# A change to a kernel

A Trainium2 kernel in raw Bass. Each change is traced through the code before it is run; then its result is given, and at the end why.

## The inputs

From the reference program:

~~~python
kernel_name = 'mk_metaformer_d1_conv_nhwc128_r4_08b6ea'
~~~

The reference program's inputs, by name, type and shape:

~~~text
x: float32 [1, 128, 128, 32]
L0_conv_Z_mask_row: float32 [1, 128, 128]
L0_conv_ln1_w: float32 [32]
L0_conv_ln1_b: float32 [32]
L0_conv_lrp_w: float32 [64, 32]
L0_conv_lrp_b: float32 [64]
L0_conv_gate_w: float32 [64, 32]
L0_conv_gate_b: float32 [64]
L0_conv_og_w: float32 [32, 32]
L0_conv_og_b: float32 [32]
L0_conv_ln2_w: float32 [32]
L0_conv_ln2_b: float32 [32]
L0_conv_op_w: float32 [32, 32]
L0_conv_out_bias: float32 [32]
L0_ffn_router_w: float32 [32, 8]
L0_ffn_router_b: float32 [8]
L0_ffn_expert_w: float32 [8, 32, 32]
L0_ffn_expert_b: float32 [8, 32]
~~~

## The kernel

This version passes the check below. Parts that the changes do not touch are left out, as marked.

~~~python
from contextlib import ExitStack
import concourse.bass as bass
from concourse import mybir
P = 128
N = 128
C = 32
E = 8
R = P // C
F1 = 4 * C
G = 8
JG = N // G
W = JG * C
CH = JG // R
WARM = 11
PARTS = 3
KW = R * PARTS * E
PIECES = [(0, 1), (1, 1), (2, 2), (4, 2), (6, 2)]
LN_C_EPS = 1e-6
LN_EPS = 1e-5
ALU = mybir.AluOpType
ACT = mybir.ActivationFunctionType
F32 = mybir.dt.float32
BF16 = mybir.dt.bfloat16
AX_X = mybir.AxisListType.X
EARLY = [("w1", R * F1), ("b1", F1), ("ln1_w", 1), ("ln1_b", 1), ("centre", P), ("mean", P), ("ident", P)]
LATE = [("mask", N), ("w4", R * 2 * C), ("router", R * E), ("expert", 2 * C), ("expert_b", 2 * C), ("ln2_w", 1), ("ln2_b", 1),
        ("og_b", R * C), ("out_b", C), ("router_b", E), ("part", PARTS), ("sel", 2 * R * P), ("prio", E)]
def columns(parts):
    at, out = 0, {}
    for name, width in parts:
        out[name] = (at, width)
        at += width
    return out, at
def bass_metaformer(nc, x_k, x_i, early, late, out):
    ecol, EW = columns(EARLY)
    lcol, LW = columns(LATE)
    with ExitStack() as ctx:
        def sb(name, width, dt=F32):
            return ctx.enter_context(nc.sbuf_tensor(name, [P, width], dt))
        def sem(name):
            return ctx.enter_context(nc.semaphore(name))
        def grid(ap, inner=C):
            return ap.rearrange("p (j c) -> p j c", c=inner)
        ps = ctx.enter_context(nc.psum_tensor("ps", [P, 8, 512], F32))
        xk = sb("xk", N * C)
        xi = sb("xi", N * C)
        lr = sb("lr", 2 * C * N)
        tri = sb("tri", N * C)
        triF = sb("triF", N * C)
# ... lines 50 to 57 left out
        gates = sb("gates", 4 * W)
        sq = sb("sq", 2 * W)
        stats = sb("stats", 4 * N)
        nmean, ssum, std, rstd = (stats[:, n * N:(n + 1) * N] for n in range(4))
# ... lines 62 to 67 left out
        w1 = sb("w1m", R * F1)
# ... lines 69 to 83 left out
        def ecp(name):
            a, w = ecol[name]
            return early_sb[:, a:a + w]
        def lcp(name):
            a, w = lcol[name]
            return late_sb[:, a:a + w]
        ident = ecp("ident")
        mask = lcp("mask")
# ... lines 92 to 100 left out
        s_sum = sem("sum_ready")
        s_cent = [sem(f"centred{n}") for n in range(len(PIECES))]
        s_sq = sem("squares_ready")
        s_var = sem("variance_ready")
        s_std = sem("std_ready")
        s_lnb = sem("shift_ready")
        s_brow = sem("bias_row_ready")
        s_w1 = sem("w1_ready")
# ... lines 109 to 112 left out
        s_gate = sem("gate_ready")
        s_gm = sem("masked_gate_ready")
        s_lr = sem("lr_ready")
# ... lines 116 to 122 left out
        s_q4 = sem("tri_squares_ready")
        s_v4 = sem("tri_sums_ready")
        s_w4 = sem("w4_ready")
        s_go = sem("gate_and_update_ready")
        s_gs = sem("out_gate_ready")
# ... lines 128 to 135 left out
        s_l5 = sem("logits_ready")
        s_v5 = sem("x1_sums_ready")
        s_cand, s_rank, s_diff, s_prob, s_rem, s_part = (
            [sem(f"{name}{n}") for n in range(2)] for name in
            ("candidates_marked", "candidates_ranked", "logit_difference_ready", "probabilities_ready",
             "remainder_ready", "part_ready"))
        s_rstd1 = sem("mixer_rstd_ready")
        s_var5 = sem("x1_variance_ready")
        s_std5 = sem("x1_std_ready")
        s_xh = sem("xhat_ready")
        s_turned = sem("turned_for_experts")
        s_turns = sem("turns_copied")
        s_xr = [[sem(f"replicated{slot}_{r}") for r in range(R)] for slot in range(2)]
        s_wc = sem("spread_weights_copied")
        s_pp = sem("pool_products_ready")
# ... lines 151 to 157 left out
        s_rstd = sem("rstd_ready")
        block = ctx.enter_context(nc.Block())
        SPREAD = [2, 3, 6, 7]
        def prod(slot, n):
            return (tri, triF)[slot][:, n * W:(n + 1) * W]
        POOL_N = [0, 4]
        VECTOR_N = [n for n in range(2 * R) if n not in POOL_N]
        VECTOR_UP_TO = [sum(n <= 2 * r + 1 for n in VECTOR_N) for r in range(R)]
        POOL_UP_TO = [sum(n <= 2 * r + 1 for n in POOL_N) for r in range(R)]
        def xrep(g, r, groups=1):
            at = (2 * r + g % 2) * W
            return (xi, x1)[g // 2 % 2][:, at:at + groups * W]
        def replicated(g):
            return 16 * R * (g // 4 + 1)
        xF = ring
        TURNS = [("x", 0), ("x", 1), ("x", 2), ("x", 3), ("w", 0), ("w", 1), ("w", 2), ("w", 3),
                 ("x", 4), ("x", 5), ("x", 6), ("x", 7), ("w", 4), ("w", 5), ("w", 6), ("w", 7)]
        def turns_up_to(kind, g):
            return TURNS.index((kind, g)) + 1
        def w3part(n, part):
            return w3[:, :].rearrange("p (h j n e) -> p h j n e", h=2, n=PARTS, e=E)[:, n, :, part, :]
        yF = sq
        result_T = x1c
        ident_b = sb("ident_b", P, BF16)
        def wait(eng, semaphore, value):
            if not isinstance(value, int) or value > 0:
                eng.wait_ge(semaphore, value)
        def groups(eng, body):
            body(0, 0)
            body(1, 1)
            with eng.Fori(1, G // 2) as turn:
                body(turn * 2, 0)
                body(turn * 2 + 1, 1)
        def ahead(eng, first, then):
            first(0, 0)
            first(1, 1)
            then(0, 0)
            first(2, 0)
            then(1, 1)
            with eng.Fori(1, G // 2 - 1) as turn:
                first(turn * 2 + 1, 1)
                then(turn * 2, 0)
                first(turn * 2 + 2, 0)
                then(turn * 2 + 1, 1)
            first(G - 1, 1)
            then(G - 2, 0)
            then(G - 1, 1)
        def far_ahead(eng, first, then):
            for g in range(2):
                first(g + 2, g)
                then(g, g)
            with eng.Fori(1, G // 2 - 1) as turn:
                for n in range(2):
                    first(turn * 2 + (n + 2), n)
                    then(turn * 2 + n, n)
            then(G - 2, 0)
            then(G - 1, 1)
        def between(eng, start, before, first, after):
            start()
            with eng.Fori(1, G // 2 - 1) as turn:
                for n in range(2):
                    before(turn * 2 + n, n)
                    first(turn * 2 + (n + 1), 1 - n)
                    after(turn * 2 + n, n)
            before(G - 2, 0)
            first(G - 1, 1)
            after(G - 2, 0)
            before(G - 1, 1)
            after(G - 1, 1)
        HN = N // 2
        X1_LAG = 2
        def piece(tile, n, inner=1):
            g, count = PIECES[n]
            return tile[:, g * JG * inner:(g + count) * JG * inner]
        def squares(n):
            return gates[:, (n % 2) * 2 * W:(n % 2) * 2 * W + PIECES[n][1] * W]
        def per_token(tile, n):
            return piece(tile, n).unsqueeze(2).broadcast_to([P, PIECES[n][1] * JG, C])
        def half(slot, p):
            b = 4 * slot + 2 * p
            return ps[:, b:b + 2, :].rearrange("p b (r f) -> p (b r) f", f=F1)
        @block.sync
        def _(sp):
            for n in range(len(PIECES)):
                sp.dma_start(piece(xk, n, C), piece(x_k, n, C)).then_inc(s_xk[n], 16)
                if n == 0:
                    sp.dma_start(early_sb[:, :], early).then_inc(s_early, 16)
            sp.dma_start(late_sb[:, :], late).then_inc(s_late, 16)
            sp.dma_start(xi[:, :], x_i).then_inc(s_xi, 16)
            for g in range(0, G, 2):
                sp.wait_ge(s_turns, turns_up_to("x", g + 1))
                for r in range(R):
                    if g >= 4:
                        sp.wait_ge(s_pr, len(VECTOR_N) * (g - 3) + VECTOR_UP_TO[r])
                        sp.wait_ge(s_pp, len(POOL_N) * (g - 3) + POOL_UP_TO[r])
                    to = xrep(g, r, groups=2)
                    for e in range(R):
                        sp.dma_start(to[C * e:C * e + C, :], xF[C * r:C * r + C, g % 4 * W:(g % 4 + 2) * W])\
                            .then_inc(s_xr[g // 2 % 2][r], 16)
            def store(g, slot):
                sp.wait_ge(s_o, g + 1)
                sp.dma_start(out[:, bass.ds(g * W, W)], result_T[:, bass.ds(g * W, W)]).then_inc(s_out, 16)
            groups(sp, store)
            sp.wait_ge(s_out, 16 * G)
        @block.gpsimd
        def _(pool):
            pool.memset(ones_b[:, :], 1.0).then_inc(s_ones, 1)
            pool.memset(warm[:, :], 1.0).then_inc(s_ones, 1)
            for n in range(1, len(PIECES)):
                pool.wait_ge(s_mean, n)
                v = grid(piece(xk, n, C))
                pool.tensor_tensor(v, v, per_token(nmean, n), ALU.add).then_inc(s_cent[n], 1)
            pool.wait_ge(s_late, 16)
            pool.tensor_scalar(w4in[:, :], lcp("w4"), lcp("ln2_w"), None, ALU.mult).then_inc(s_p2, 1)
            pool.tensor_copy(lnb2[:, :], lcp("ln2_b").broadcast_to([P, P])).then_inc(s_p2, 1)
            def masked(g, slot):
                for p in range(2):
                    pool.wait_ge(s_gate, 2 * g + (p + 1))
                    v = grid(gates[:, (2 * slot + p) * W:(2 * slot + p + 1) * W], 2 * C)
                    m = mask[:, bass.ds(g * JG + 8 * p, 8)].unsqueeze(2).broadcast_to([P, 8, 2 * C])
                    pool.tensor_tensor(v, v, m, ALU.mult).then_inc(s_gm, 1)
            groups(pool, masked)
            pool.wait_ge(s_xi, 16)
            pool.wait_ge(s_trs, 4)
            pool.wait_ge(s_trd, 4)
            def residual(g, slot):
                pool.tensor_tensor(xi[:, bass.ds(g * W, W)], xi[:, bass.ds(g * W, W)],
                                   tri[:, bass.ds(g * W, W)], ALU.add).then_inc(s_res, 1)
            groups(pool, residual)
            def shifted(g, slot):
                pool.wait_ge(s_u1, g + 1)
                v = grid(sq[:, slot * W:(slot + 1) * W])
                pool.tensor_tensor(v, v, cb[:, :].unsqueeze(1).broadcast_to([P, JG, C]), ALU.add)\
                    .then_inc(s_u2, 1)
            groups(pool, shifted)
            def rank(n, at):
                v = grid(tk[at][:, n * HN * E:(n + 1) * HN * E], E)
                pool.wait_ge(s_cand[n], at // 2 + 1)
                pool.tensor_tensor(v, v, lcp("prio").unsqueeze(1).broadcast_to([P, HN, E]),
                                   ALU.mult).then_inc(s_rank[n], 1)
            def xhat(g):
                v = grid(x1c[:, g * W:(g + 1) * W])
                pool.tensor_tensor(v, v, rstd[:, g * JG:(g + 1) * JG].unsqueeze(2).broadcast_to([P, JG, C]),
                                   ALU.mult).then_inc(s_xh, 1)
            for n in range(2):
                pool.wait_ge(s_rstd, n + 1)
                xhat(4 * n)
                xhat(4 * n + 1)
                rank(n, 0)
                xhat(4 * n + 2)
                rank(n, 2)
                xhat(4 * n + 3)
            for g in range(G):
                wait(pool, s_y, g - 1)
                for a, n in enumerate(POOL_N):
                    pool.wait_ge(s_wc, len(POOL_N) * g + (a + 1))
                    pool.wait_ge(s_xr[g // 2 % 2][n // 2], replicated(g))
                    pool.tensor_tensor(prod(g % 2, n), wcopy[:, a * W:(a + 1) * W], xrep(g, n // 2),
                                       ALU.mult).then_inc(s_pp, 1)
        @block.scalar
        def _(act):
            def square_piece(n):
                act.wait_ge(s_cent[n], 1)
                wait(act, s_sum, n - 1)
                act.activation(squares(n), piece(xk, n, C), ACT.Square).then_inc(s_sq, 1)
            def root_piece(n):
                act.wait_ge(s_var, n + 1)
                act.activation(piece(std, n), piece(ssum, n), ACT.Sqrt).then_inc(s_std, 1)
            def root(n, ready, done, count):
                act.wait_ge(ready, count)
                act.activation(std[:, n * HN:(n + 1) * HN], ssum[:, n * HN:(n + 1) * HN], ACT.Sqrt).then_inc(done, 1)
            def evacuate(g, slot):
                act.wait_ge(s_tp, g + 1)
                act.activation(fring[:, slot * W:(slot + 1) * W], ps[:, 4 * slot, :], ACT.Copy, bias=1.0).then_inc(s_xT, 1)
            act.wait_ge(s_ones, 1)
            act.activation(pair[:, 0:1], ones_b[:, 0:1], ACT.Sqrt)
            square_piece(0)
            act.wait_ge(s_early, 16)
            act.activation(w1in[:, :], ecp("w1"), ACT.Identity, scale=ecp("ln1_w")).then_inc(s_lnb, 1)
            act.activation(lnb[:, :], ecp("mean"), ACT.Identity, scale=ecp("ln1_b")).then_inc(s_lnb, 1)
            root_piece(0)
            square_piece(1)
            evacuate(0, 0)
            root_piece(1)
            square_piece(2)
            evacuate(1, 1)
            square_piece(3)
            root_piece(2)
            square_piece(4)
            root_piece(3)
            root_piece(4)
            def gate(p):
                def body(g, slot):
                    act.wait_ge(s_proj, 2 * g + (p + 1))
                    act.activation(grid(gates[:, (2 * slot + p) * W:(2 * slot + p + 1) * W], 2 * C),
                                   half(slot, p)[:, :, 0:2 * C], ACT.Sigmoid).then_inc(s_gate, 1)
                return body
            def start():
                gate(0)(0, 0)
                gate(1)(0, 0)
                gate(0)(1, 1)
                evacuate(2, 0)
                gate(1)(1, 1)
            between(act, start, gate(0), evacuate, gate(1))
            for b in range(0, 8, 2):
                act.wait_ge(s_tri, b + 1)
                act.activation(grid(tri[:, :])[:, :, 4 * b:4 * b + 4].rearrange("p j c -> p c j"),
                               ps[:, b, :].rearrange("p (c j) -> p c j", c=4), ACT.Copy).then_inc(s_trs, 1)
            def triF_copy(g, slot):
                act.wait_ge(s_t4, g + 1)
                act.activation(triF[:, bass.ds(g * W, W)], ps[:, slot, :], ACT.Copy).then_inc(s_f4, 1)
            def square4(g, slot):
                act.wait_ge(s_c4, g + 1)
                wait(act, s_v4, g - 1)
                act.activation(gates[:, slot * W:(slot + 1) * W], ps[:, 2 + slot, :], ACT.Square).then_inc(s_q4, 1)
            ahead(act, triF_copy, square4)
            for n in range(2):
                root(n, s_var, s_std, len(PIECES) + 1 + n)
            def out_gate(g, slot):
                act.wait_ge(s_go, g + 1)
                wait(act, s_u3, g - 1)
                act.activation(grid(gates[:, slot * W:(slot + 1) * W]),
                               grid(ps[:, 4 + 2 * slot, :]),
                               ACT.Sigmoid).then_inc(s_gs, 1)
            def x1F_copy(g, slot):
                act.wait_ge(s_t5, g + 1)
                act.activation(x1F[:, g * W:(g + 1) * W], ps[:, slot, :], ACT.Copy).then_inc(s_f5, 1)
            rc = ps[:, 2:4, 0:2 * R * (C + E)].rearrange("p b (j f) -> p b j f", f=C + E)
            def square5(g, slot):
                act.wait_ge(s_c5, g + 1)
                act.activation(x1c[:, g * W:(g + 1) * W].rearrange("p (b j c) -> p b j c", b=2, c=C),
                               rc[:, :, :, 0:C], ACT.Copy).then_inc(s_l5, 1)
                act.activation(logit[:, g * JG * E:(g + 1) * JG * E].rearrange("p (b j c) -> p b j c", b=2, c=E),
                               rc[:, :, :, C:C + E], ACT.Copy).then_inc(s_l5, 1)
                wait(act, s_v5, g - 1)
                act.activation(gates[:, (2 + slot) * W:(3 + slot) * W].rearrange("p (b j c) -> p b j c", b=2, c=C),
                               rc[:, :, :, 0:C], ACT.Square).then_inc(s_q5, 1)
            for t in range(G + X1_LAG + 1):
                if t < G:
                    out_gate(t, t % 2)
                if t == G:
                    root(0, s_var5, s_std5, 1)
                if X1_LAG <= t < G + X1_LAG:
                    x1F_copy(t - X1_LAG, (t - X1_LAG) % 2)
                if t > X1_LAG:
                    square5(t - X1_LAG - 1, (t - X1_LAG - 1) % 2)
            def probabilities(n):
                lo, hi = n * HN, (n + 1) * HN
                act.wait_ge(s_diff[n], 1)
                act.activation(pair[:, 2 * N + lo:2 * N + hi], pair[:, N + lo:N + hi], ACT.Sigmoid,
                               scale=-1.0).then_inc(s_prob[n], 1)
                act.activation(pair[:, 3 * N + lo:3 * N + hi], pair[:, N + lo:N + hi], ACT.Sigmoid)\
                   .then_inc(s_prob[n], 1)
            def round_part(n, part):
                act.wait_ge(s_rem[n], part + 1)
                act.activation(w3part(n, part), grid(tk[0][:, n * HN * E:(n + 1) * HN * E], E),
                               ACT.Copy).then_inc(s_part[n], 1)
            def turn_copy(kind, g):
                t = turns_up_to(kind, g)
                act.wait_ge(s_turned, t)
                bank = ps[:, (t - 1) % 2, :]
                if kind == "w":
                    act.activation(w3F[0:KW, g * W:(g + 1) * W], bank[0:KW, 0:W // 2].bitcast(BF16),
                                   ACT.Copy).then_inc(s_turns, 1)
                    return
                if g >= 4:
                    for r in range(R):
                        act.wait_ge(s_xr[g // 2 % 2][r], replicated(g - 4))
                act.activation(xF[:, g % 4 * W:(g % 4 + 1) * W], bank, ACT.Copy, bias=1.0).then_inc(s_turns, 1)
            def weights_copy(g, a):
                act.wait_ge(s_wb, 8 * g + (POOL_N[a] + 1))
                wait(act, s_pp, len(POOL_N) * g + (a + 1 - len(POOL_N)))
                act.activation(wcopy[:, a * W:(a + 1) * W], ps[:, SPREAD[POOL_N[a] % 4], :], ACT.Copy).then_inc(s_wc, 1)
            def result(g, slot):
                act.wait_ge(s_bk, g + 1)
                act.activation(result_T[:, bass.ds(g * W, W)], ps[:, 4 + slot, :], ACT.Copy).then_inc(s_o, 1)
            def step(g, slot):
                for a in range(len(POOL_N)):
                    weights_copy(g, a)
                result(g - 2, slot)
            turn_copy("x", 0)
            turn_copy("x", 1)
            root(1, s_var5, s_std5, 2)
            turn_copy("x", 2)
            turn_copy("x", 3)
            probabilities(0)
            round_part(0, 0)
            round_part(0, 1)
            probabilities(1)
# ... lines 447 to 473 left out
        def _(pe):
# ... lines 475 to 478 left out
            pe.matmul(ps[:, 7, :], lnb[:, :], ecp("w1"), start=True, stop=False)
            pe.matmul(ps[:, 7, :], centre, w1in[:, :], start=False, stop=True).then_inc(s_brow, 1)
            def turn_x(g, slot):
                pe.wait_ge(s_xs, g + 1)
                wait(pe, s_lr, 2 * g - 3)
                for q in range(CH):
                    t = pe.transpose(ps[:, 4 * slot, q * P:(q + 1) * P],
                                     ering[:, slot * W + q * P:slot * W + (q + 1) * P], ident)
                t.then_inc(s_tp, 1)
            def project(p):
                def body(g, slot):
                    if p == 0:
                        pe.wait_ge(s_xT, g + 1)
                    else:
                        wait(pe, s_lr, 2 * g - 2)
                    for q in range(2 * p, 2 * p + 2):
                        m = pe.matmul(ps[:, 4 * slot + q, :], fring[:, slot * W + q * P:slot * W + (q + 1) * P],
                                      w1[:, :], start=True, stop=True)
                    m.then_inc(s_proj, 1)
                return body
            def start():
                turn_x(0, 0)
                pe.wait_ge(s_w1, 1)
                project(0)(0, 0)
                turn_x(1, 1)
                project(1)(0, 0)
                project(0)(1, 1)
                project(1)(1, 1)
                turn_x(2, 0)
            between(pe, start, project(0), turn_x, project(1))
            pe.wait_ge(s_p2, 2)
            pe.wait_ge(s_lr, 2 * G - 2)
            pe.matmul(ps[:, 3, 0:R * 2 * C], lnb2[:, :], lcp("w4"), start=True, stop=True).then_inc(s_brow, 1)
            pe.matmul(ps[:, 3, R * 2 * C:2 * R * 2 * C], centre, w4in[:, :], start=True, stop=True).then_inc(s_brow, 1)
            pe.matmul(ps[:, 2, 0:R * E], centre, lcp("router"), start=True, stop=True).then_inc(s_brow, 1)
            pe.matmul(ps[:, 2, R * E:R * E + 2 * C], centre, lcp("expert"), start=True, stop=True).then_inc(s_brow, 1)
            pe.wait_ge(s_lr, 2 * G)
            for c in range(C):
                if c == 8:
# ... lines 518 to 522 left out
            def turn_tri(g):
                for q in range(CH):
                    t = pe.transpose(ps[:, g % 2, q * P:(q + 1) * P], tri[:, g * W + q * P:g * W + (q + 1) * P], ident)
                t.then_inc(s_t4, 1)
            def centre_tri(g):
                pe.wait_ge(s_f4, g + 1)
                if g >= 2:
                    pe.wait_ge(s_q4, g - 1)
                for q in range(CH):
                    m = pe.matmul(ps[:, 2 + g % 2, q * P:(q + 1) * P], triF[:, g * W + q * P:g * W + (q + 1) * P],
                                  centre, start=True, stop=True)
                m.then_inc(s_c4, 1)
# ... lines 535 to 556 left out
            def turn_x1(g):
                pe.wait_ge(s_x1, g + 1)
                for q in range(CH):
                    t = pe.transpose(ps[:, g % 2, q * P:(q + 1) * P], x1[:, g * W + q * P:g * W + (q + 1) * P], ident)
                t.then_inc(s_t5, 1)
            def centre_x1(g):
                pe.wait_ge(s_f5, g + 1)
                wait(pe, s_q5, g)
                if g == 0:
                    pe.wait_ge(s_q4, G)
                for q in range(CH):
                    m = pe.matmul(ps[:, 2 + q // 2, (q % 2) * R * (C + E):(q % 2 + 1) * R * (C + E)],
                                  x1F[:, g * W + q * P:g * W + (q + 1) * P], rcm[:, :], start=True, stop=True)
                m.then_inc(s_c5, 1)
# ... lines 571 to 595 left out
            def used_before(numbers, n):
                if n >= 4:
                    return sum(m <= n - 4 for m in numbers)
                return sum(m <= n + 4 for m in numbers) - len(numbers)
            def spread(g, slot, r):
                for h in range(2):
                    n = 2 * r + h
                    if (n + 4) % 8 in POOL_N:
                        wait(pe, s_wc, len(POOL_N) * g + used_before(POOL_N, n))
                    else:
                        wait(pe, s_pr, len(VECTOR_N) * g + used_before(VECTOR_N, n))
                    pe.matmul(ps[:, SPREAD[n % 4], :], selb[0:KW, n * P:(n + 1) * P],
                              w3F[0:KW, bass.ds(g * W, W)], start=True, stop=True).then_inc(s_wb, 1)
            def sum_experts(g, slot, h):
                if h == 0:
                    wait(pe, s_o, g - 1)
                    pe.wait_ge(s_pr, len(VECTOR_N) * (g + 1))
                    pe.wait_ge(s_pp, len(POOL_N) * (g + 1))
                for r in range(R):
                    m = pe.matmul(ps[C * r:C * r + C, 4 + slot, :], wexp[:, h * C:(h + 1) * C],
                                  prod(slot, 2 * r + h), start=(h == 0), stop=(h == 1))
                if h == 1:
                    m.then_inc(s_y, 1)
            def turn_back(g, slot):
                pe.wait_ge(s_yf, g + 1)
                for q in range(CH):
                    t = pe.transpose(ps[:, 4 + slot, q * P:(q + 1) * P],
                                     yF[:, slot * W + q * P:slot * W + (q + 1) * P], ident)
                t.then_inc(s_bk, 1)
            def step(g, slot, sums, backs):
                spread(g, slot, 0)
                spread(g, slot, 1)
                if sums:
                    sum_experts(g - 1, 1 - slot, 0)
                spread(g, slot, 2)
                if sums:
                    sum_experts(g - 1, 1 - slot, 1)
                spread(g, slot, 3)
                if backs:
                    turn_back(g - 2, slot)
# ... lines 636 to 648 left out
            step(3, 1, True, True)
            pe.wait_ge(s_turns, len(TURNS))
            with pe.Fori(2, G // 2) as turn:
                for n in range(2):
# ... lines 653 to 658 left out
        def _(dve):
            steps = [0]
            def link(ins):
                steps[0] += 1
                ins.then_inc(s_dve, 1)
                dve.wait_ge(s_dve, steps[0])
            def over(small, n, inner):
                return small.unsqueeze(2).broadcast_to([P, n, inner])
            def split_selected(value, other, part, to):
                sel = lcp("part")
                link(dve.tensor_copy(part, value))
# ... lines 670 to 676 left out
                link(dve.scalar_tensor_tensor(out=to, in0=part, scalar=sel[:, 2:3], in1=other,
                                              op0=ALU.mult, op1=ALU.add))
            def sum_piece(n):
                dve.wait_ge(s_xk[n], 16)
                link(dve.tensor_reduce(piece(ssum, n), grid(piece(xk, n, C)), AX_X, ALU.add))
                if n == 0:
                    v = grid(piece(xk, 0, C))
                    dve.scalar_tensor_tensor(out=v, in0=per_token(ssum, 0), scalar=-1.0 / C, in1=v,
                                             op0=ALU.mult, op1=ALU.add).then_inc(s_cent[0], 1)
                else:
                    dve.tensor_scalar(piece(nmean, n), piece(ssum, n), -1.0 / C, None, ALU.mult).then_inc(s_mean, 1)
            def sum_squares(n):
                dve.wait_ge(s_sq, n + 1)
                dve.tensor_reduce(piece(ssum, n), grid(squares(n)), AX_X, ALU.add).then_inc(s_sum, 1)
                dve.wait_ge(s_sum, n + 1)
                dve.tensor_scalar(piece(ssum, n), piece(ssum, n), (1.0 + LN_EPS) / C, LN_C_EPS * LN_EPS,
                                  ALU.mult, ALU.add).then_inc(s_var, 1)
            def normalise_piece(n):
                dve.wait_ge(s_std, n + 1)
                dve.reciprocal(piece(rstd, n), piece(std, n)).then_inc(s_rstd1, 1)
            def variance(n, done):
                dve.tensor_scalar(half_of(ssum, n), half_of(ssum, n), 1.0 / C, LN_EPS, ALU.mult, ALU.add)\
                   .then_inc(done, 1)
            def half_of(stat, n):
                return stat[:, n * HN:(n + 1) * HN]
            def normaliser(n, ready, count, done):
                dve.wait_ge(ready, count)
                dve.reciprocal(half_of(rstd, n), half_of(std, n)).then_inc(done, 1)
                dve.wait_ge(done, count)
            def scaled(g, slot):
                wait(dve, s_tp, g - 1)
                dve.tensor_tensor(grid(ering[:, slot * W:(slot + 1) * W]), grid(xk[:, :])[:, bass.ds(g * JG, JG), :],
                                  over(rstd[:, bass.ds(g * JG, JG)], JG, C), ALU.mult).then_inc(s_xs, 1)
            def gated(g, slot):
                for p in range(2):
                    dve.wait_ge(s_gm, 2 * g + (p + 1))
                    dve.tensor_tensor(lr[:, :].rearrange("p (f i) -> p i f", i=N)[:, bass.ds(g * JG + 8 * p, 8), :],
                                      half(slot, p)[:, :, 2 * C:4 * C],
                                      grid(gates[:, (2 * slot + p) * W:(2 * slot + p + 1) * W], 2 * C),
                                      ALU.mult).then_inc(s_lr, 1)
            sum_piece(0)
            sum_squares(0)
            sum_piece(1)
            normalise_piece(0)
            dve.wait_ge(s_rstd1, 1)
            scaled(0, 0)
            dve.wait_ge(s_brow, 1)
            dve.scalar_tensor_tensor(out=w1[:, :].rearrange("p (r f) -> p r f", f=F1),
                                     in0=ecp("b1").unsqueeze(1).broadcast_to([P, R, F1]), scalar=1.0 / P,
                                     in1=ps[:, 7, :].rearrange("p (r f) -> p r f", f=F1),
                                     op0=ALU.mult, op1=ALU.add).then_inc(s_w1, 1)
            sum_piece(2)
            sum_squares(1)
            sum_piece(3)
            normalise_piece(1)
            dve.wait_ge(s_rstd1, 2)
            scaled(1, 1)
            sum_squares(2)
            sum_piece(4)
            sum_squares(3)
            normalise_piece(2)
            sum_squares(4)
            normalise_piece(3)
            normalise_piece(4)
            dve.wait_ge(s_rstd1, len(PIECES))
            far_ahead(dve, scaled, gated)
            dve.wait_ge(s_brow, 5)
            rv = rcm[:, :].rearrange("p (r f) -> p r f", f=C + E)
            dve.tensor_copy(w4[:, 0:P], lcp("w4")[:, 0:P])
            dve.scalar_tensor_tensor(out=wexp[:, :], in0=lcp("expert_b"), scalar=1.0 / C,
                                     in1=ps[:, 2, R * E:R * E + 2 * C], op0=ALU.mult, op1=ALU.add)
            dve.tensor_tensor(cb[:, :], ps[:, 3, P:P + C], lcp("out_b"), ALU.add)
# ... lines 749 to 756 left out
            for b in range(1, 8, 2):
                dve.wait_ge(s_tri, b + 1)
                dve.tensor_copy(grid(tri[:, :])[:, :, 4 * b:4 * b + 4].rearrange("p j c -> p c j"),
                                ps[:, b, :].rearrange("p (c j) -> p c j", c=4)).then_inc(s_trd, 1)
            def sums(squares, done, at):
                def body(g, slot):
                    dve.wait_ge(squares, g + 1)
                    dve.tensor_reduce(ssum[:, bass.ds(g * JG, JG)], grid(gates[:, (at + slot) * W:(at + slot + 1) * W]),
                                      AX_X, ALU.add).then_inc(done, 1)
                return body
            groups(dve, sums(s_q4, s_v4, 0))
            dve.wait_ge(s_v4, G)
            for n in range(2):
                variance(n, s_var)
            for n in range(2):
                normaliser(n, s_std, len(PIECES) + 1 + n, s_rstd1)
            def update(g, slot):
                dve.wait_ge(s_go, g + 1)
                wait(dve, s_x1, g - 1)
                dve.tensor_tensor(grid(sq[:, slot * W:(slot + 1) * W]),
                                  grid(ps[:, 5 + 2 * slot, :]),
                                  over(rstd[:, bass.ds(g * JG, JG)], JG, C), ALU.mult).then_inc(s_u1, 1)
            def close(g, slot):
                dve.wait_ge(s_u2, g + 1)
                dve.wait_ge(s_gs, g + 1)
                v = sq[:, slot * W:(slot + 1) * W]
                dve.tensor_tensor(v, v, gates[:, slot * W:(slot + 1) * W], ALU.mult).then_inc(s_u3, 1)
                dve.wait_ge(s_res, g + 1)
                dve.wait_ge(s_u3, g + 1)
                dve.tensor_tensor(x1[:, bass.ds(g * W, W)], v, xi[:, bass.ds(g * W, W)], ALU.add).then_inc(s_x1, 1)
            def sums5(g):
                sums(s_q5, s_v5, 2)(g, g % 2)
            for t in range(G + 1):
                if t < G:
                    update(t, t % 2)
                if t > 0:
                    close(t - 1, (t - 1) % 2)
                if X1_LAG + 1 < t < G:
                    sums5(t - X1_LAG - 2)
            def of(tile, n, inner=E):
                return tile[:, n * HN * inner:(n + 1) * HN * inner]
            def each(tile, n):
                return grid(of(tile, n), E)
            best, gap, p1, p2 = (pair[:, n * N:(n + 1) * N] for n in range(4))
            top = ssum
            first, rest, second = tk
            def candidates(values, largest, to, n):
                link(dve.tensor_reduce(of(largest, n, 1), each(values, n), AX_X, ALU.max))
                dve.tensor_tensor(each(to, n), each(values, n), over(of(largest, n, 1), HN, E),
                                  ALU.is_equal).then_inc(s_cand[n], 1)
            def pick(to, n, count):
                dve.wait_ge(s_rank[n], count)
                link(dve.tensor_reduce(of(top, n, 1), each(to, n), AX_X, ALU.max))
                link(dve.tensor_tensor(each(to, n), each(to, n), over(of(top, n, 1), HN, E), ALU.is_equal))
            def first_candidates(n):
                link(dve.tensor_tensor(each(logit, n), each(logit, n), over(half_of(rstd, n), HN, E), ALU.mult))
                link(dve.tensor_tensor(each(logit, n), each(logit, n),
                                       lcp("router_b").unsqueeze(1).broadcast_to([P, HN, E]), ALU.add))
                candidates(logit, best, first, n)
            def second_candidates(n):
                pick(first, n, 1)
                link(dve.scalar_tensor_tensor(out=of(rest, n), in0=of(first, n), scalar=-1e30, in1=of(logit, n),
                                              op0=ALU.mult, op1=ALU.add))
                candidates(rest, gap, second, n)
                dve.wait_ge(s_cand[n], 2)
                dve.tensor_tensor(of(gap, n, 1), of(gap, n, 1), of(best, n, 1), ALU.subtract).then_inc(s_diff[n], 1)
            def weigh(n):
                dve.wait_ge(s_prob[n], 2)
                link(dve.tensor_tensor(each(first, n), each(first, n), over(of(p1, n, 1), HN, E), ALU.mult))
                link(dve.tensor_tensor(each(second, n), each(second, n), over(of(p2, n, 1), HN, E), ALU.mult))
                dve.tensor_tensor(of(first, n), of(first, n), of(second, n), ALU.add).then_inc(s_rem[n], 1)
            def remainder(n, part):
                dve.wait_ge(s_part[n], part + 1)
                dve.tensor_tensor(each(first, n), each(first, n), w3part(n, part), ALU.subtract).then_inc(s_rem[n], 1)
            dve.wait_ge(s_v5, G // 2)
            variance(0, s_var5)
            sums5(G - 4)
            normaliser(0, s_std5, 1, s_rstd)
            first_candidates(0)
            sums5(G - 3)
            sums5(G - 2)
            second_candidates(0)
            sums5(G - 1)
            dve.wait_ge(s_v5, G)
            variance(1, s_var5)
            pick(second, 0, 2)
            normaliser(1, s_std5, 2, s_rstd)
            first_candidates(1)
            weigh(0)
            remainder(0, 0)
            second_candidates(1)
            remainder(0, 1)
            pick(second, 1, 2)
            weigh(1)
            remainder(1, 0)
            def products(g, slot):
                wait(dve, s_y, g - 1)
                for n in VECTOR_N:
                    dve.wait_ge(s_xr[g // 2 % 2][n // 2], replicated(g))
                    dve.wait_ge(s_wb, 8 * g + (n + 1))
                    dve.tensor_tensor(prod(slot, n), ps[:, SPREAD[n % 4], :], xrep(g, n // 2),
                                      ALU.mult).then_inc(s_pr, 1)
            def add_x1(g, slot):
                dve.wait_ge(s_y, g + 1)
                wait(dve, s_bk, g - 1)
                dve.tensor_tensor(yF[:, slot * W:(slot + 1) * W], ps[:, 4 + slot, :],
                                  x1F[:, bass.ds(g * W, W)], ALU.add).then_inc(s_yf, 1)
            products(0, 0)
            remainder(1, 1)
# ... lines 866 to 871 left out
_OUT = ((1, N, N, C), "float32")
def kernel(**inputs):
# ... lines 874 to 879 left out
    def blocks(m):
        out = _np.zeros((R, m.shape[0], R, m.shape[1]), f32)
        for r in range(R):
            out[r, :, r, :] = m
        return out.reshape(R * m.shape[0], R * m.shape[1])
    def rows(v, times=1):
        return _np.tile(v, times)[None, :].repeat(P, axis=0)
    def column(v):
        return _np.tile(v, R)[:, None]
    ident = _np.eye(P, dtype=f32)
    centre = blocks(_np.eye(C, dtype=f32) - _np.full((C, C), 1.0 / C, f32))
    part = _np.eye(P, PARTS, dtype=f32)
# ... lines 892 to 919 left out
    args = [nc.dram_tensor(n, v.shape, _mybir.dt.from_np(v.dtype), kind="ExternalInput").ap()
            for n, v in arrays.items()]
    out = nc.dram_tensor("out_0", (N, N * C), _mybir.dt.from_np(_np.dtype(_OUT[1])), kind="ExternalOutput").ap()
# ... lines 923 to 926 left out
~~~

## The check

Each version is built for the chip and then run in the instruction-level simulator with its race detector on. The run must end, and the outputs must be finite and agree with the reference within bounds. A version can fail by a data race, a semaphore race, a deadlock, NaN or inf, wrong values, a read of memory that it has not written, or a refusal by the build. The simulator fills memory that was never written with NaN and refuses most reads of bytes that still belong to an earlier tile.

## Change 1, to the kernel above

~~~diff
--- before.py
+++ after.py
@@ -14,13 +14,17 @@
 WARM = 11
 PARTS = 3
 KW = R * PARTS * E
-PIECES = [(0, 1), (1, 1), (2, 2), (4, 2), (6, 2)]
+PIECES = [(0, 1), (1, 1), (2, 1), (3, 1), (4, 2), (6, 2)]
+ROOTED = 2
+GUESS = 0x5F3759DF - (1 << 22) - (1 << 31)
+ITERATIONS = 3
 LN_C_EPS = 1e-6
 LN_EPS = 1e-5
 ALU = mybir.AluOpType
 ACT = mybir.ActivationFunctionType
 F32 = mybir.dt.float32
 BF16 = mybir.dt.bfloat16
+I32 = mybir.dt.int32
 AX_X = mybir.AxisListType.X
 EARLY = [("w1", R * F1), ("b1", F1), ("ln1_w", 1), ("ln1_b", 1), ("centre", P), ("mean", P), ("ident", P)]
 LATE = [("mask", N), ("w4", R * 2 * C), ("router", R * E), ("expert", 2 * C), ("expert_b", 2 * C), ("ln2_w", 1), ("ln2_b", 1),
@@ -139,9 +143,6 @@
             [sem(f"{name}{n}") for n in range(2)] for name in
             ("candidates_marked", "candidates_ranked", "logit_difference_ready", "probabilities_ready",
              "remainder_ready", "part_ready"))
-        s_rstd1 = sem("mixer_rstd_ready")
-        s_var5 = sem("x1_variance_ready")
-        s_std5 = sem("x1_std_ready")
         s_xh = sem("xhat_ready")
         s_turned = sem("turned_for_experts")
         s_turns = sem("turns_copied")
@@ -202,10 +203,8 @@
             first(G - 1, 1)
             then(G - 2, 0)
             then(G - 1, 1)
-        def far_ahead(eng, first, then):
-            for g in range(2):
-                first(g + 2, g)
-                then(g, g)
+        def far_ahead(eng, start, first, then):
+            start()
             with eng.Fori(1, G // 2 - 1) as turn:
                 for n in range(2):
                     first(turn * 2 + (n + 2), n)
@@ -230,7 +229,7 @@
             g, count = PIECES[n]
             return tile[:, g * JG * inner:(g + count) * JG * inner]
         def squares(n):
-            return gates[:, (n % 2) * 2 * W:(n % 2) * 2 * W + PIECES[n][1] * W]
+            return piece(triF, n, C)
         def per_token(tile, n):
             return piece(tile, n).unsqueeze(2).broadcast_to([P, PIECES[n][1] * JG, C])
         def half(slot, p):
@@ -263,20 +262,31 @@
         def _(pool):
             pool.memset(ones_b[:, :], 1.0).then_inc(s_ones, 1)
             pool.memset(warm[:, :], 1.0).then_inc(s_ones, 1)
-            for n in range(1, len(PIECES)):
+            def centred(n):
                 pool.wait_ge(s_mean, n)
                 v = grid(piece(xk, n, C))
                 pool.tensor_tensor(v, v, per_token(nmean, n), ALU.add).then_inc(s_cent[n], 1)
+            def masked(g, slot, p):
+                pool.wait_ge(s_gate, 2 * g + (p + 1))
+                v = grid(gates[:, (2 * slot + p) * W:(2 * slot + p + 1) * W], 2 * C)
+                m = mask[:, bass.ds(g * JG + 8 * p, 8)].unsqueeze(2).broadcast_to([P, 8, 2 * C])
+                pool.tensor_tensor(v, v, m, ALU.mult).then_inc(s_gm, 1)
+            centred(1)
+            centred(2)
+            centred(3)
             pool.wait_ge(s_late, 16)
+            masked(0, 0, 0)
+            centred(4)
+            masked(0, 0, 1)
+            centred(5)
+            masked(1, 1, 0)
+            masked(1, 1, 1)
             pool.tensor_scalar(w4in[:, :], lcp("w4"), lcp("ln2_w"), None, ALU.mult).then_inc(s_p2, 1)
             pool.tensor_copy(lnb2[:, :], lcp("ln2_b").broadcast_to([P, P])).then_inc(s_p2, 1)
-            def masked(g, slot):
-                for p in range(2):
-                    pool.wait_ge(s_gate, 2 * g + (p + 1))
-                    v = grid(gates[:, (2 * slot + p) * W:(2 * slot + p + 1) * W], 2 * C)
-                    m = mask[:, bass.ds(g * JG + 8 * p, 8)].unsqueeze(2).broadcast_to([P, 8, 2 * C])
-                    pool.tensor_tensor(v, v, m, ALU.mult).then_inc(s_gm, 1)
-            groups(pool, masked)
+            with pool.Fori(1, G // 2) as turn:
+                for n in range(2):
+                    for p in range(2):
+                        masked(turn * 2 + n, n, p)
             pool.wait_ge(s_xi, 16)
             pool.wait_ge(s_trs, 4)
             pool.wait_ge(s_trd, 4)
@@ -318,14 +328,10 @@
         def _(act):
             def square_piece(n):
                 act.wait_ge(s_cent[n], 1)
-                wait(act, s_sum, n - 1)
                 act.activation(squares(n), piece(xk, n, C), ACT.Square).then_inc(s_sq, 1)
             def root_piece(n):
                 act.wait_ge(s_var, n + 1)
                 act.activation(piece(std, n), piece(ssum, n), ACT.Sqrt).then_inc(s_std, 1)
-            def root(n, ready, done, count):
-                act.wait_ge(ready, count)
-                act.activation(std[:, n * HN:(n + 1) * HN], ssum[:, n * HN:(n + 1) * HN], ACT.Sqrt).then_inc(done, 1)
             def evacuate(g, slot):
                 act.wait_ge(s_tp, g + 1)
                 act.activation(fring[:, slot * W:(slot + 1) * W], ps[:, 4 * slot, :], ACT.Copy, bias=1.0).then_inc(s_xT, 1)
@@ -338,14 +344,8 @@
             root_piece(0)
             square_piece(1)
             evacuate(0, 0)
+            square_piece(2)
             root_piece(1)
-            square_piece(2)
-            evacuate(1, 1)
-            square_piece(3)
-            root_piece(2)
-            square_piece(4)
-            root_piece(3)
-            root_piece(4)
             def gate(p):
                 def body(g, slot):
                     act.wait_ge(s_proj, 2 * g + (p + 1))
@@ -353,11 +353,15 @@
                                    half(slot, p)[:, :, 0:2 * C], ACT.Sigmoid).then_inc(s_gate, 1)
                 return body
             def start():
+                evacuate(1, 1)
                 gate(0)(0, 0)
+                square_piece(3)
                 gate(1)(0, 0)
                 gate(0)(1, 1)
+                square_piece(4)
                 evacuate(2, 0)
                 gate(1)(1, 1)
+                square_piece(5)
             between(act, start, gate(0), evacuate, gate(1))
             for b in range(0, 8, 2):
                 act.wait_ge(s_tri, b + 1)
@@ -371,8 +375,6 @@
                 wait(act, s_v4, g - 1)
                 act.activation(gates[:, slot * W:(slot + 1) * W], ps[:, 2 + slot, :], ACT.Square).then_inc(s_q4, 1)
             ahead(act, triF_copy, square4)
-            for n in range(2):
-                root(n, s_var, s_std, len(PIECES) + 1 + n)
             def out_gate(g, slot):
                 act.wait_ge(s_go, g + 1)
                 wait(act, s_u3, g - 1)
@@ -395,8 +397,6 @@
             for t in range(G + X1_LAG + 1):
                 if t < G:
                     out_gate(t, t % 2)
-                if t == G:
-                    root(0, s_var5, s_std5, 1)
                 if X1_LAG <= t < G + X1_LAG:
                     x1F_copy(t - X1_LAG, (t - X1_LAG) % 2)
                 if t > X1_LAG:
@@ -437,7 +437,6 @@
                 result(g - 2, slot)
             turn_copy("x", 0)
             turn_copy("x", 1)
-            root(1, s_var5, s_std5, 2)
             turn_copy("x", 2)
             turn_copy("x", 3)
             probabilities(0)
@@ -503,8 +502,8 @@
                 turn_x(1, 1)
                 project(1)(0, 0)
                 project(0)(1, 1)
+                turn_x(2, 0)
                 project(1)(1, 1)
-                turn_x(2, 0)
             between(pe, start, project(0), turn_x, project(1))
             pe.wait_ge(s_p2, 2)
             pe.wait_ge(s_lr, 2 * G - 2)
@@ -689,57 +688,84 @@
                 dve.wait_ge(s_sq, n + 1)
                 dve.tensor_reduce(piece(ssum, n), grid(squares(n)), AX_X, ALU.add).then_inc(s_sum, 1)
                 dve.wait_ge(s_sum, n + 1)
-                dve.tensor_scalar(piece(ssum, n), piece(ssum, n), (1.0 + LN_EPS) / C, LN_C_EPS * LN_EPS,
-                                  ALU.mult, ALU.add).then_inc(s_var, 1)
+                part = 1.0 if n < ROOTED else 0.5
+                m = dve.tensor_scalar(piece(ssum, n), piece(ssum, n), part * (1.0 + LN_EPS) / C,
+                                      part * LN_C_EPS * LN_EPS, ALU.mult, ALU.add)
+                if n < ROOTED:
+                    m.then_inc(s_var, 1)
+                else:
+                    link(m)
+                    guess(piece(rstd, n), piece(ssum, n))
             def normalise_piece(n):
                 dve.wait_ge(s_std, n + 1)
-                dve.reciprocal(piece(rstd, n), piece(std, n)).then_inc(s_rstd1, 1)
-            def variance(n, done):
-                dve.tensor_scalar(half_of(ssum, n), half_of(ssum, n), 1.0 / C, LN_EPS, ALU.mult, ALU.add)\
-                   .then_inc(done, 1)
+                link(dve.reciprocal(piece(rstd, n), piece(std, n)))
+            def guess(root, halved):
+                link(dve.tensor_scalar(root.bitcast(I32), halved.bitcast(I32), -0.5, float(GUESS), ALU.mult, ALU.add))
+            def refine(root, halved, temp):
+                link(dve.tensor_tensor(temp, root, root, ALU.mult))
+                link(dve.tensor_tensor(temp, temp, halved, ALU.mult))
+                link(dve.scalar_tensor_tensor(out=root, in0=temp, scalar=-1.5, in1=root, op0=ALU.add, op1=ALU.mult))
+            def refine_piece(n):
+                refine(piece(rstd, n), piece(ssum, n), piece(std, n))
             def half_of(stat, n):
                 return stat[:, n * HN:(n + 1) * HN]
-            def normaliser(n, ready, count, done):
-                dve.wait_ge(ready, count)
-                dve.reciprocal(half_of(rstd, n), half_of(std, n)).then_inc(done, 1)
-                dve.wait_ge(done, count)
+            def halved_variance(n):
+                link(dve.tensor_scalar(half_of(ssum, n), half_of(ssum, n), 0.5 / C, 0.5 * LN_EPS, ALU.mult, ALU.add))
+                guess(half_of(rstd, n), half_of(ssum, n))
+            def refine_half(n):
+                refine(half_of(rstd, n), half_of(ssum, n), half_of(std, n))
             def scaled(g, slot):
                 wait(dve, s_tp, g - 1)
                 dve.tensor_tensor(grid(ering[:, slot * W:(slot + 1) * W]), grid(xk[:, :])[:, bass.ds(g * JG, JG), :],
                                   over(rstd[:, bass.ds(g * JG, JG)], JG, C), ALU.mult).then_inc(s_xs, 1)
+            def gated_part(g, slot, p):
+                dve.wait_ge(s_gm, 2 * g + (p + 1))
+                dve.tensor_tensor(lr[:, :].rearrange("p (f i) -> p i f", i=N)[:, bass.ds(g * JG + 8 * p, 8), :],
+                                  half(slot, p)[:, :, 2 * C:4 * C],
+                                  grid(gates[:, (2 * slot + p) * W:(2 * slot + p + 1) * W], 2 * C),
+                                  ALU.mult).then_inc(s_lr, 1)
             def gated(g, slot):
-                for p in range(2):
-                    dve.wait_ge(s_gm, 2 * g + (p + 1))
-                    dve.tensor_tensor(lr[:, :].rearrange("p (f i) -> p i f", i=N)[:, bass.ds(g * JG + 8 * p, 8), :],
-                                      half(slot, p)[:, :, 2 * C:4 * C],
-                                      grid(gates[:, (2 * slot + p) * W:(2 * slot + p + 1) * W], 2 * C),
-                                      ALU.mult).then_inc(s_lr, 1)
-            sum_piece(0)
-            sum_squares(0)
-            sum_piece(1)
-            normalise_piece(0)
-            dve.wait_ge(s_rstd1, 1)
-            scaled(0, 0)
-            dve.wait_ge(s_brow, 1)
-            dve.scalar_tensor_tensor(out=w1[:, :].rearrange("p (r f) -> p r f", f=F1),
-                                     in0=ecp("b1").unsqueeze(1).broadcast_to([P, R, F1]), scalar=1.0 / P,
-                                     in1=ps[:, 7, :].rearrange("p (r f) -> p r f", f=F1),
-                                     op0=ALU.mult, op1=ALU.add).then_inc(s_w1, 1)
-            sum_piece(2)
-            sum_squares(1)
-            sum_piece(3)
-            normalise_piece(1)
-            dve.wait_ge(s_rstd1, 2)
-            scaled(1, 1)
-            sum_squares(2)
-            sum_piece(4)
-            sum_squares(3)
-            normalise_piece(2)
-            sum_squares(4)
-            normalise_piece(3)
-            normalise_piece(4)
-            dve.wait_ge(s_rstd1, len(PIECES))
-            far_ahead(dve, scaled, gated)
+                gated_part(g, slot, 0)
+                gated_part(g, slot, 1)
+            def start():
+                sum_piece(0)
+                sum_squares(0)
+                sum_piece(1)
+                normalise_piece(0)
+                scaled(0, 0)
+                sum_piece(2)
+                dve.wait_ge(s_brow, 1)
+                dve.scalar_tensor_tensor(out=w1[:, :].rearrange("p (r f) -> p r f", f=F1),
+                                         in0=ecp("b1").unsqueeze(1).broadcast_to([P, R, F1]), scalar=1.0 / P,
+                                         in1=ps[:, 7, :].rearrange("p (r f) -> p r f", f=F1),
+                                         op0=ALU.mult, op1=ALU.add).then_inc(s_w1, 1)
+                sum_squares(1)
+                sum_piece(3)
+                normalise_piece(1)
+                scaled(1, 1)
+                sum_squares(2)
+                refine_piece(2)
+                sum_piece(4)
+                refine_piece(2)
+                gated_part(0, 0, 0)
+                refine_piece(2)
+                scaled(2, 0)
+                sum_squares(3)
+                gated_part(0, 0, 1)
+                sum_piece(5)
+                for _ in range(ITERATIONS):
+                    refine_piece(3)
+                scaled(3, 1)
+                sum_squares(4)
+                gated_part(1, 1, 0)
+                refine_piece(4)
+                gated_part(1, 1, 1)
+                for _ in range(ITERATIONS - 1):
+                    refine_piece(4)
+                sum_squares(5)
+                for _ in range(ITERATIONS):
+                    refine_piece(5)
+            far_ahead(dve, start, scaled, gated)
             dve.wait_ge(s_brow, 5)
             rv = rcm[:, :].rearrange("p (r f) -> p r f", f=C + E)
             dve.tensor_copy(w4[:, 0:P], lcp("w4")[:, 0:P])
@@ -764,12 +790,16 @@
                     dve.tensor_reduce(ssum[:, bass.ds(g * JG, JG)], grid(gates[:, (at + slot) * W:(at + slot + 1) * W]),
                                       AX_X, ALU.add).then_inc(done, 1)
                 return body
-            groups(dve, sums(s_q4, s_v4, 0))
+            for g in range(G // 2):
+                sums(s_q4, s_v4, 0)(g, g % 2)
+            dve.wait_ge(s_v4, G // 2)
+            halved_variance(0)
+            for g in range(G // 2, G):
+                sums(s_q4, s_v4, 0)(g, g % 2)
+                if g - G // 2 < ITERATIONS:
+                    refine_half(0)
             dve.wait_ge(s_v4, G)
-            for n in range(2):
-                variance(n, s_var)
-            for n in range(2):
-                normaliser(n, s_std, len(PIECES) + 1 + n, s_rstd1)
+            halved_variance(1)
             def update(g, slot):
                 dve.wait_ge(s_go, g + 1)
                 wait(dve, s_x1, g - 1)
@@ -791,8 +821,16 @@
                     update(t, t % 2)
                 if t > 0:
                     close(t - 1, (t - 1) % 2)
+                if t < ITERATIONS:
+                    refine_half(1)
                 if X1_LAG + 1 < t < G:
                     sums5(t - X1_LAG - 2)
+            dve.wait_ge(s_v5, G // 2)
+            halved_variance(0)
+            sums5(G - 4)
+            for _ in range(ITERATIONS):
+                refine_half(0)
+            dve.engine_nop().then_inc(s_rstd, 1)
             def of(tile, n, inner=E):
                 return tile[:, n * HN * inner:(n + 1) * HN * inner]
             def each(tile, n):
@@ -828,19 +866,17 @@
             def remainder(n, part):
                 dve.wait_ge(s_part[n], part + 1)
                 dve.tensor_tensor(each(first, n), each(first, n), w3part(n, part), ALU.subtract).then_inc(s_rem[n], 1)
-            dve.wait_ge(s_v5, G // 2)
-            variance(0, s_var5)
-            sums5(G - 4)
-            normaliser(0, s_std5, 1, s_rstd)
             first_candidates(0)
             sums5(G - 3)
             sums5(G - 2)
             second_candidates(0)
             sums5(G - 1)
             dve.wait_ge(s_v5, G)
-            variance(1, s_var5)
+            halved_variance(1)
+            for _ in range(ITERATIONS):
+                refine_half(1)
+            dve.engine_nop().then_inc(s_rstd, 1)
             pick(second, 0, 2)
-            normaliser(1, s_std5, 2, s_rstd)
             first_candidates(1)
             weigh(0)
             remainder(0, 0)
~~~

### Trace

1. Hunks in the diff's order.
   - Constants: PIECES goes from five to six entries, (2,2) becoming (2,1) and (3,1). ROOTED, GUESS, ITERATIONS and I32 are new.
   - Semaphores `s_rstd1`, `s_var5` and `s_std5` go.
   - `far_ahead` takes a `start`.
   - `squares(n)` moves from `gates` to `piece(triF, n, C)`.
   - Pool interleaves `centred` and `masked`, the latter split by p.
   - ACT: `square_piece` loses its `s_sum` wait; `root` and its uses go; squares 3 to 5 move into `start`.
   - PE: `turn_x(2, 0)` moves before `project(1)(1, 1)`.
   - DVE: pieces 2 to 5, both mixer halves and both x1 halves get rstd by a bit guess plus Newton steps; `start` is rewritten; `sums(s_q4…)` is unrolled; `engine_nop` increments `s_rstd`.

2. Pieces. Counts 1+1+1+1+2+2 = 8 groups, starts 0,1,2,3,4,6, so all columns are covered once. `s_cent` is sized by `len(PIECES)`. The creation of `s_xk` is among lines left out; it is not guessed at.

3. Is the guess numerically right? `-0.5*bits(h) + GUESS` with h half the variance. GUESS = 1597463007 − 4194304 − 2147483648 = −554214945. For h = 0.5, bits are 1056964608, and the result is −1082697249, which fits int32 and as a pattern is 0xBF7759DF, about −0.966. The 2^22 term accounts for halving and the 2^31 term sets the sign. The DVE converts integers to fp32, exact only below 2^24 as the Trainium skill says for the Vector engine, so the pattern is rounded by some tens of units. That is negligible for a seed.

4. Does the sign come out positive? `refine` forms (h·r² − 1.5)·r. From −0.966: temp 0.467, then −1.033·−0.966 = +0.998, then about −1.000, then +1.000. Three flips from a negative seed end positive, and a 3.4 % error falls to about 0.2 %, 5e-6, then fp32 level. The count must be odd everywhere, and here it should be three.
   - Piece 2: after `sum_squares(2)`, after `sum_piece(4)`, after `gated_part(0, 0, 0)`: three, then `scaled(2, 0)`.
   - Piece 3: three. Piece 4: 1 + 2. Piece 5: three.
   - Half 0: g−4 = 0,1,2. Half 1: t = 0,1,2, and its first reader is `update(4)`.
   - Both x1 halves: three each, before the nop.
   
   The sign is therefore right at every use.

5. Legality of the new operands. int32 in and out of `tensor_scalar` in SBUF with fp32 immediates suits an engine that converts streams. `refine` uses fp32 SBUF operands all starting at partition 0, so no quadrant mismatch arises. `temp` is `std`; each `refine` writes it before reading it, so NaN fill in pieces 2 to 5 is never read.

6. Same-engine read-after-write. The skill's Vector engine page warns that DRAIN does not make this safe. `guess`, all three steps of `refine`, `halved_variance`, the reciprocal and the scaled variance of unrooted pieces go through `link`, which waits on `s_dve`. For rooted pieces `s_var` goes to ACT and `s_std` returns. `sum_squares` waits `s_sum` between its two instructions. Is a `link` now inside a Fori, where its Python count would break? `start` runs before `with eng.Fori`, and the unrolled loops are Python loops, so none is.

7. `squares` in `triF`. Writers: ACT pieces 0..5 at disjoint columns, so the dropped `s_sum` wait guarded reuse that no longer exists. Later `triF_copy` overwrites. Could it precede the DVE's `sum_squares` read? That read's completion is waited on by `dve.wait_ge(s_sum, n + 1)`, later DVE work increments `s_lr`, PE waits `s_lr` 2G, and then `s_tri`, tri copies, `s_t4` lead to the copy. Ordered.

8. Deadlock trace of the opening.
   - ACT: square 0, root 0 needs `s_var` 1. DVE then does `sum_piece(1)`, root's `s_std` 1, `scaled(0, 0)`.
   - Pool: `centred(1)` gives `s_cent[1]`; ACT squares 1; PE `turn_x(0, 0)`; ACT evacuates 0, then square 2 needs `s_mean` 2, given by `sum_piece(2)`, before the `s_brow` wait.
   - DVE `sum_squares(1)` needs `s_sq` 2, ready; ACT root 1; `sum_piece(3)`; `scaled(1, 1)`; `sum_squares(2)` needs `s_sq` 3, ready; `sum_piece(4)`.
   - `gated_part(0, 0, 0)` needs `s_gm` 1, from Pool after `centred(3)` (`s_mean` 3, given) and `s_gate` 1. ACT evacuates 1 first: `s_tp` 2 follows `project(0)(0, 0)` and `s_xs` 2.
   - `scaled(2, 0)` needs `s_tp` 1. `sum_squares(3)` needs square 3, after `gate(0)(0, 0)` only.
   - `gated_part(0, 0, 1)` needs `s_gm` 2: Pool's `centred(4)` has `s_mean` 4; `s_gate` 2 follows `project(1)(0, 0)`.
   - `sum_piece(5)` then frees `centred(5)`. `sum_squares(4)` needs square 4, after `s_proj` 3 and `s_cent[4]`: ready.
   - `gated_part(1, 1, 0)` needs `s_gm` 3, after `centred(5)`: ready. `gated_part(1, 1, 1)` needs `gate(1)(1, 1)`, after `evacuate(2, 0)`: PE `turn_x(2, 0)` needs `s_xs` 3 and `s_lr` 1, both earlier. Then square 5, `sum_squares(5)`.
   
   Every wait is fed by an earlier item.

9. Loop trips. `far_ahead` turn 1 runs scaled 4,5 and gated 2,3; turn 2 scaled 6,7 and gated 4,5; the tail gates 6,7. With `start` covering scaled 0..3 and gated 0,1 the counts reach `s_xs` 8 and `s_lr` 16. Pool's Fori covers masked 2..7, giving `s_gm` 16 in order.

10. PSUM in the moved PE order. `turn_x(2, 0)` writes bank 0; `s_lr` ≥ 1 means `half(0, 0)`, banks 0 and 1, was read by both ACT and DVE. DVE may then read banks 2 and 3, which are different. `project(1)(1, 1)` writes 6 and 7; bank 7's bias row was consumed before `s_w1`. `evacuate(2, 0)` overwrites `fring` slot 0 after both projections of group 0, since matmuls complete in program order. For `gates` slot 0, gate(0) of group 2 follows `s_lr` 1 and gate(1) follows `project(1)`'s `s_lr` 2. No bank or slot is shared in time.

11. Is xk centred before `scaled` reads it? `scaled(n)` follows `sum_squares(n)`, whose `s_sq` follows `s_cent[n]`; for groups 4..7, `sum_squares(5)` stands before the loop. Closed by `act.wait_ge(s_cent[n], 1)`.

12. Late rstd and ssum. `halved_variance(0)` after `s_v4` 4 touches half 0 while `sums` 4..7 write half 1. In the update loop `sums5(0)` writes ssum half 0 from t = 4, after half 0's refinement. `sums5(4..7)` write half 1 after t = 2. `top = ssum` half 0 is written in `pick` after half 0 is refined, and `pick(first, 1…)` comes after half 1. Pool reads rstd half 1 only after `s_rstd` 2; the nop follows a linked write, so the increment carries that completion.

13. Waits lost with `root(1, s_var5…)`. ACT's `turn_copy("x", 2)` no longer follows DVE's half 1. SP then overwrites `x1` after `s_turns` 4. Last reader of `x1` is `turn_x1(7)`; ACT's `x1F_copy(7)` waits `s_t5` 8 and precedes every `turn_copy`. ACT is strict FIFO, so that holds. Pool's `s_rstd` 2 wait comes after `rank(0, 2)`, and `second_candidates(0)` precedes the second nop, so no cycle forms. The `xhat` reads of x1c follow `s_v5`, thus `s_q5`, after the ACT copies.

14. Weighing. No fault is found. Residual doubt lies in the builder's acceptance of `engine_nop` and of the int32 bitcast, and in left-out allocations. The riskiest new access is the squares in `triF`, closed by `dve.wait_ge(s_sum, n + 1)` and the `s_lr` chain. The forecast is that the version passes.

Verdict before the run: it passes the check (chance of passing: 83 in 100).

### Result

The version failed with a data race.

~~~text
RaceCondition: Single-core race (core 0)
WRITE(gates) without proper synchronization with prior op READ(gates) which is DVE instruction #128, but this WRITE is only synchronized with DVE instructions through #124.
Prior Instruction I-1893 : DVE TensorReduce wait:S[tri_squares_ready]>=7 out=[dt.float32@stats_set+224:[[512, 128], [1, 16]]] in=[dt.float32@gates_set:[[2048, 128], [32, 16], [1, 32]]] op=AluOpType.add axis=AxisListType.X  update:S[tri_sums_ready]++1
Current Instruction I-546 : ACT Activation wait:S[gate_and_update_ready]>=1 out=[dt.float32@gates_set:[[2048, 128], [1, 512]]] in=[dt.float32@ps_set+2048:[[4096, 128], [1, 512]], 0, 1, 0] func=ActivationFunctionType.Sigmoid  update:S[out_gate_ready]++1
~~~

## Trying a fix

The prior operation is the DVE's `sums(s_q4, s_v4, 0)` for group 6: its wait is `tri_squares_ready` >= 7, and it reads slot 0 of `gates`. The current one is ACT's `out_gate(0, 0)`, with wait `gate_and_update_ready` >= 1, writing the 512 columns of slot 0. `wait(act, s_u3, g - 1)` waits for nothing at group 0. In `square4`, ACT's last wait on `s_v4` is for 6, which covers groups 0 to 5 only. Before the change, ACT's two `root` calls waited for `s_var`, which the DVE raised after `dve.wait_ge(s_v4, G)`. Deleting `root(n, s_var, s_std, len(PIECES) + 1 + n)` removed that order. `out_gate(1, 1)` has the same gap against group 7's sum in slot 1. ACT must again wait for all eight sums; one wait before `out_gate` covers both slots and restores no square root.

~~~diff
--- before.py
+++ after.py
@@ -376,4 +376,5 @@
                 act.activation(gates[:, slot * W:(slot + 1) * W], ps[:, 2 + slot, :], ACT.Square).then_inc(s_q4, 1)
             ahead(act, triF_copy, square4)
+            act.wait_ge(s_v4, G)
             def out_gate(g, slot):
                 act.wait_ge(s_go, g + 1)
~~~

`s_v4` rises once per group sum, so G is reached exactly when groups 6 and 7 have been read, and both slots of `gates` are then free. No deadlock follows: the sums need only `s_q4` up to 8, which ACT raises inside `ahead` before the new wait, and the linked refinements between them need nothing from ACT. Later reuse of `gates` keeps its `s_u3` and `s_v5` waits. The remaining risk is another order that the removed roots carried, through tiles in left-out lines. Chance of passing: 84 in 100.

The patched version passed the check.

The run confirms that the wait closes the reported race; the patched version was not run on a chip. It cures the fault and brings back no square root. "ACT must again wait for all eight sums" is false for `out_gate(0, 0)`: 7 sums suffice for slot 0, and 8 are needed for slot 1. The patch gives up the overlap of that first gate with group 7's sum; waits inside `out_gate` could keep it. The report names only slot 0. That `out_gate(1, 1)` had the same gap is inferred, because the PE lines that raise `s_go` are left out.

## Why change 1 failed

The rule is that an engine may overwrite bytes that another engine reads only when a wait, direct or through a chain of semaphores, orders the write after those reads have completed. It follows from the Trainium skill's architecture page, by which engines run in parallel and synchronize only through semaphores. Before the change the `s_var` wait inside the mixer's `root` calls gave ACT that order, though it was written for the square root's input.

On a chip the ordering is equally absent. Wrong sums there are possible; not run.

The trace in hindsight. Step 13 went wrong. It is headed by the waits lost with `root(1, s_var5…)` and examines only that call. The mixer's pair of calls right after `ahead(act, triF_copy, square4)` was never visited, although step 1 listed "`root` and its uses go". Asking what ACT writes next leads to `out_gate(0, 0)`.

Step 10 tests `gates` only in the gating loop; it does not follow the buffer on to `square4`, the reduces that read it and `out_gate`, its next writer.

Step 14 then found no fault and named the squares in `triF` the riskiest new access, while the race was on `gates`. In the patched version the wait on `s_v4` stands at the place that step 13 passed over.

To carry over. When a change deletes a wait on another engine, alone or with its instruction, list the later accesses that the wait ordered and recount, buffer by buffer, which remaining wait or chain of waits covers the other engine's last reads and writes of the same bytes.
